# A change to a kernel

A Trainium2 kernel in raw Bass. Each change is traced through the code before it is run; then its result is given, and at the end why.

## The inputs

From the reference program:

~~~python
kernel_name = 'mk_conv_attn_hybrid_d2_conv_nhwc384_r4_f24f1f'
~~~

The reference program's inputs, by name, type and shape:

~~~text
x: float32 [32, 16, 16, 96]
L0_conv_w_qkv: float32 [96, 288]
L0_conv_b_qkv: float32 [288]
L0_conv_w_proj: float32 [96, 96]
L0_conv_b_proj: float32 [96]
L1_attn_qkv_w: float32 [96, 288]
L1_attn_qkv_b: float32 [288]
L1_attn_proj_w: float32 [96, 96]
L1_attn_proj_b: float32 [96]
L1_attn_lambda_k1: float32 [12, 8]
L1_attn_lambda_v1: float32 [12, 8]
L1_attn_lambda_k2: float32 [12, 8]
L1_attn_lambda_v2: float32 [12, 8]
L1_ffn_gate_w: float32 [96, 4]
L1_ffn_gate_b: float32 [4]
L1_ffn_w1: float32 [4, 96, 384]
L1_ffn_b1: float32 [4, 384]
L1_ffn_w2: float32 [4, 384, 96]
L1_ffn_b2: float32 [4, 96]
~~~

## The kernel

This version passes the check below. Parts that the changes do not touch are left out, as marked.

~~~python
from contextlib import ExitStack
import math
import numpy as np
import concourse.bass as bass
from concourse import mybir
F32 = mybir.dt.float32
F32R = mybir.dt.float32r
I32 = mybir.dt.int32
BF16 = mybir.dt.bfloat16
ALU = mybir.AluOpType
ACT = mybir.ActivationFunctionType
AX = mybir.AxisListType
B, HI, WI, C = 32, 16, 16, 96
WS = 8
NH, HD = 12, 8
T = WS * WS
TP = 2 * T
IM = 2
NB = B // IM
NI = HI * WI // TP
NP = IM * NI
N = IM * HI * WI
NIT = HI * WI
NW = N // T
# ... lines 25 to 31 stand in the diff
SCALE = HD ** -0.5
LAMBDA_INIT = 0.8 - 0.6 * math.exp(-0.3)
GN_EPS, LN_EPS = 1e-5, 1e-5
NE, HID = 4, 4 * C
CH = HID // 128
FT = 512
NFT = NB * N // FT
FP = FT // TP
NPA = NB * NP
# ... lines 41 to 46 stand in the diff
            return ctx.enter_context(nc.sbuf_tensor(name, shape, dt))
        def sem(name):
            return ctx.enter_context(nc.semaphore(name))
        ident = sb("ident", [128, 128])
        group_mean = sb("group_mean", [C, C])
        head_of = sb("head_of", [C, NH])
        head_rows = sb("head_rows", [NH, C])
# ... lines 54 to 60 left out
        minus_half = sb("minus_half", [128, NP])
        ln_eps = sb("ln_eps", [128, NP])
# ... lines 63 to 70 stand in the diff
        wproj1 = sb("wproj1", [C, C])
        bproj1 = sb("bproj1", [C + 1, C])
# ... lines 73 to 76 left out
        lam_in = sb("lam_in", [NH, 4, HD])
        lam_prod = sb("lam_prod", [NH, 2, HD])
        lam_sum = sb("lam_sum", [NH, 2])
        lam_exp = sb("lam_exp", [NH, 2])
        lam_dif = sb("lam_dif", [NH, 1])
        lam_keep = sb("lam_keep", [NH, 1])
# ... lines 83 to 87 left out
        h2T_all = sb("h2T_all", [C + 1, NB * N])
        scores = sb("scores", [128, NPA, NE])
        parts_room = sb("parts_room", [128, 2, PARTS * N // 2])
        parts = [parts_room[0:C, n, :].bitcast(BF16).rearrange("c (a n) -> c a n", a=PARTS) for n in range(2)]
        rest_room = sb("rest_room", [128, 2, N])
# ... lines 93 to 97 left out
        g_max, g_sum, g_rsum = [parts_room[:, 1, at:at + NPA] for at in range(2 * NPA * NE, 2 * NPA * NE + 3 * NPA, NPA)]
# ... lines 99 to 101 left out
        def sb1(name, shape, dt=F32):
            return phase1.enter_context(nc.sbuf_tensor(name, shape, dt))
        x_in = [sb1(f"x_in{u}", [128, NP, C]) for u in range(2)]
        x_res = [sb1(f"x_res{u}", [128, NP, C]) for u in range(2)]
        xT = sb1("xT", [C, N])
# ... lines 107 to 111 left out
        gn_spread = sb1("gn_spread", [C, IM])
        gn_var = sb1("gn_var", [C, IM])
# ... lines 114 to 121 stand in the diff
        probs = [sb1(f"probs{p}", [128, HP, TP]) for p in range(2)]
        o_sb = sb1("o_sb", [C, IM, 2 * NIT])
        o_rden = sb1("o_rden", [128, NI * NH])
        o_norm = sb1("o_norm", [128, NP * NH, HD])
        oT_sb = sb1("oT_sb", [C + 1, N])
# ... lines 127 to 132 left out
        h1T = [sb1(f"h1T{u}", [C + 1, N]) for u in range(2)]
# ... lines 134 to 144 left out
        h2T = sb1("h2T", [C + 1, N])
# ... lines 146 to 153 left out
        out_sb = [sb(f"out_sb{u}", [128, FP, C]) for u in range(2)]
        mix_dram = nc.dram_tensor("mix_dram", [NPA, NE, 128], F32, kind="Internal").ap()
        parts_dram = nc.dram_tensor("parts_dram", [2, 2, PARTS, C, N], BF16, kind="Internal").ap()
        ps = ctx.enter_context(nc.psum_tensor("ps", [128, 8, 512], F32))
        FRONT, TAIL_A, TAIL_B, OUT_B = 0, 1, 2, 7
        S_BANKS, P_BANKS = 3, 5
# ... lines 160 to 163 left out
        v_ps = ps[:, FRONT, 0:NW * HP * HD].rearrange("p (w a d) -> p w a d", w=NW, d=HD)
        s_ps = ps[:, S_BANKS:S_BANKS + 2, 0:HP * T].rearrange("p b (h s) -> p b h s", s=T)
        pT_ps = ps[:, P_BANKS:P_BANKS + 2, 0:3 * TP]
        max_ps = ps[KROWS:KROWS + MROWS, P_BANKS, 3 * TP:3 * TP + TP // 2].bitcast(BF16)
        o_ps = ps[0:C, OUT_B, :]
        oT1_ps = ps[:, TAIL_A, 0:NI * NH * 16].rearrange("p (h d) -> p h d", d=16)
# ... lines 170 to 172 left out
        kv_ps = [ps[:, bank, 0:NI * 2 * C].rearrange("p (q c) -> p q c", q=NI) for bank in (TAIL_A, TAIL_B)]
# ... lines 174 to 184 left out
        lam_loaded = sem("lam_loaded")
        weights_loaded = sem("weights_loaded")
        experts_loaded = sem("experts_loaded")
        x_loaded = [sem(f"x_loaded{u}") for u in range(2)]
        parts_stored = sem("parts_stored")
        packed_loaded = sem("packed_loaded")
        mix_stored = sem("mix_stored")
        mix_loaded = [sem(f"mix_loaded{u}") for u in range(2)]
        out_stored = [sem(f"out_stored{u}") for u in range(2)]
        pool_const = sem("pool_const")
        zeros_set = sem("zeros_set")
# ... lines 196 to 204 left out
        lam_col_copied = sem("lam_col_copied")
        wq1T_copied = sem("wq1T_copied")
# ... lines 207 to 213 stand in the diff
        gn_stat_step = sem("gn_stat_step")
        gn_stats_ready = sem("gn_stats_ready")
# ... lines 216 to 230 left out
        k_ready = sem("k_ready")
        k_part1 = sem("k_part1")
# ... lines 233 to 239 stand in the diff
        neg_max_ready = sem("neg_max_ready")
        max_part1 = sem("max_part1")
# ... lines 242 to 244 left out
        shifted_ready = sem("shifted_ready")
# ... lines 246 to 281 left out
        h2T_kept = sem("h2T_kept")
# ... lines 283 to 301 left out
        out_ready = sem("out_ready")
        blk = ctx.enter_context(nc.Block())
# ... lines 304 to 310 stand in the diff
            return k + (u + n) // 2, (u + n) % 2
        def flat_weights(n):
            pattern = ("p e n -> p (e n)", "p e c n -> p (e c n)")[n]
            parts_of = (up_parts, down_parts)[n]
            return [v.rearrange(pattern) for v in ((up_w, down_w)[n], parts_of[0][:], parts_of[1][:])]
        def schedule(eng, iteration, also=None):
            def one(b):
# ... lines 318 to 320 left out
            for b in range(2):
                one(b)
            with eng.Fori(1, NB // 2 - 1) as k:
                for u in range(2):
                    iteration(k, u, True, True, True, True, True)
            for b in range(NB - 2, NB + 1):
                one(b)
        @blk.sync
        def _(sp):
            def load(dst, src, s):
# ... lines 331 to 361 stand in the diff
            load_block(x_in[1], 0, 1, x_loaded[1])
            for n, a in enumerate((lk1, lv1, lk2, lv2)):
# ... lines 364 to 373 stand in the diff
            load(wqkv1[C:C + 1, :], b1a.rearrange("(a n) -> a n", a=1), weights_loaded)
            load(wproj1[:, :], wp1, weights_loaded)
            load(gate_w[0:C, :], gw, weights_loaded)
            load(gate_w[C:C + 1, :], gb.rearrange("(a n) -> a n", a=1), weights_loaded)
            sp.wait_ge(zeros_set, 3)
            load(bproj1[C:C + 1, :], bp1.rearrange("(a n) -> a n", a=1), weights_loaded)
            pack(0, 0)
            def fetch(k, u):
                met(sp)
                sp.wait_ge(x_kept, nth(k, u) - 2)
                sp.wait_ge(xT_ready, nth(k, u) - 2)
                load_block(x_in[u], k, u, x_loaded[u])
# ... lines 386 to 388 left out
            load(up_w[0:C, :, :], ew1.rearrange("e c n -> c e n"), experts_loaded)
            load(up_w[C:C + 1, :, :], eb1.rearrange("(a e) n -> a e n", a=1), experts_loaded)
            load(down_w[:, :, :, :].rearrange("p e c n -> p (e c) n"),
                 ew2.rearrange("e (c p) n -> p (e c) n", p=128), experts_loaded)
            sp.dma_start(down_b[:, :], eb2.rearrange("e n -> n e"), allow_slow_non_contiguous=True)\
                .then_inc(experts_loaded, 16)
            with sp.Fori(1, NB // 2 - 1) as k:
# ... lines 396 to 400 left out
            def store_mix(half):
                sp.wait_ge(mixT_copied, half + 1)
                sp.dma_start(mix_dram[half * NPA // 2:(half + 1) * NPA // 2, :, :].rearrange("t e n -> (t e) n"),
                             mixT[:, half, :]).then_inc(mix_stored, 16)
                sp.wait_ge(mix_stored, 16 * (half + 1))
            def load_mix(t, u):
                src = mix_dram[bass.ds(t * FP, FP), :, :].rearrange("(a t) e n -> a (t e n)", a=1)
                load(mix_rows[u][:, :, :, :].rearrange("p t e n -> p (t e n)"), src.broadcast_to([C, FP * NE * 128]),
# ... lines 409 to 421 stand in the diff
            for u in range(2):
                sp.wait_ge(scaled_step, 7 * (u + 1))
# ... lines 424 to 426 left out
            with sp.Fori(1, NFT // 2 - 1) as k:
                for u in range(2):
                    sp.wait_ge(scaled_step, 7 * nth(k, u))
                    load_mix(2 * k + u + 2, u)
                    store(k, u)
# ... lines 432 to 438 stand in the diff
            pool.memset(group_mean[:, :], 1.0 / GC).then_inc(pool_const, 1)
            pool.memset(head_of[:, :], 1.0).then_inc(pool_const, 1)
            pool.memset(head_rows[:, :], 1.0).then_inc(pool_const, 1)
            pool.memset(block[:, :], 1.0).then_inc(pool_const, 1)
            pool.memset(lower[:, :, :], 1.0).then_inc(pool_const, 1)
# ... lines 444 to 451 stand in the diff
            pool.affine_select(out=ident[:, :], in_=ident[:, :], compare_op=ALU.not_equal, fill=1.0, base=0,
                               pattern=[[-1, 128]], channel_multiplier=1).then_inc(pool_const, 1)
            groups = group_mean[:, :].rearrange("p (g c) -> p g c", c=GC)
            blocks = block[:, :].rearrange("p (h d) -> p h d", d=HD)
            keep(group_mean, groups, [[-GC, C // GC], [0, GC]], 0, 1, 0)
            keep(head_of, head_of[:, :], [[-HD, NH]], 0, 1, 0)
# ... lines 458 to 471 stand in the diff
            pool.memset(h1T[0][C:C + 1, :], 1.0).then_inc(consts_ready, 1)
            pool.memset(h1T[1][C:C + 1, :], 1.0).then_inc(consts_ready, 1)
            pool.memset(h2T[C:C + 1, :], 1.0).then_inc(consts_ready, 1)
            pool.memset(head_keys[:, :, :, :], 0.0).then_inc(kpad_step, 1)
# ... lines 476 to 482 stand in the diff
                pool.tensor_tensor(gn_rstd[:, :], gn_var[:, :], minus_half[0:C, 0:IM], ALU.pow)\
# ... lines 484 to 493 left out
            def input_parts(t, u):
                first, second = in_parts[u]
                pool.wait_ge(in_part1, t + 1)
                pool.tensor_tensor(second[:, :], h2T_all[:, bass.ds(t * FT, FT)], first[:, :].bitcast(F32),
                                   ALU.subtract).then_inc(in_part2, 1)
            def iteration(k, u, norm, project, attend, tail_a, tail_b):
                if project:
# ... lines 501 to 510 left out
                    ln_rstd(*after(k, u, -1), ln1_mv, ln1_var, ln1_rstd, ln1_mv_ready, ln1_var_ready, ln1_rstd_ready)
# ... lines 512 to 524 stand in the diff
            schedule(pool, iteration, lambda: (weight_second_part(0), weight_second_part(1)))
            iteration(NB // 2, 1, False, False, False, False, True)
            with pool.Fori(1, NFT // 2) as k:
                for u in range(2):
                    input_parts(2 * k + u, u)
# ... lines 530 to 536 stand in the diff
                last.then_inc(xT_ready, 1)
            def gmean(k, u):
# ... lines 539 to 549 left out
            def v_proj(k, u, half):
                pe.wait_ge(k_rest, nth(k, u))
                if half:
                    pe.wait_ge(v_copied, 2 * nth(k, u) - 1)
                wv = wqkv0[:, 2 * C:3 * C].rearrange("p (a b d) -> p a b d", b=2, d=HD)
                for w in range(half * NWI, (half + 1) * NWI):
                    for odd in range(2):
                        last = pe.matmul(v_ps[odd * T:(odd + 1) * T, w, :, :], xh[u][:, w * T:(w + 1) * T],
                                         wv[:, :, odd, :], start=True, stop=True)
                last.then_inc(v_ready, 1)
# ... lines 560 to 574 stand in the diff
                pe.wait_ge(max_part2, done + 1)
                pe.wait_ge(probs_ready, done)
                pe.transpose(max_ps, neg_max_parts[:, :], ident_b[:, :]).then_inc(max_ready, 1)
# ... lines 578 to 591 stand in the diff
                pe.wait_ge(probs_ready, done + 1)
                pe.wait_ge(v_copied, 2 * (2 * k + u) + p // NI + 1)
                if p % NI == 0:
                    pe.wait_ge(o_copied, IM * (2 * k + u) + p // NI)
                for w2 in range(2):
                    w = 2 * p + w2
                    at = (w % NWI) * T
                    for hp in range(HP):
                        g, r = hp % 3, hp // 3
                        last = pe.matmul(o_ps[g * VW:(g + 1) * VW, r * NIT + at:r * NIT + at + T],
                                         v_heads[u][:, w, hp, :], probs[p % 2][:, hp, w2 * T:(w2 + 1) * T],
                                         start=True, stop=True)
                last.then_inc(pv_done, 1)
            def oT1(k, u, im):
# ... lines 606 to 609 left out
                elif not (is_first(k) and u == 0):
                    pe.wait_ge(feat_ready, done - 1)
                for p in range(NI):
# ... lines 613 to 616 left out
            def oT2(k, u):
                pe.wait_ge(o_norm_ready, IM * nth(k, u))
                for p in range(NP):
                    last = pe.transpose(oT2_ps[:, p * TP:(p + 1) * TP],
                                        o_norm[:, p * NH:(p + 1) * NH, :].rearrange("p h d -> p (h d)"), ident[:, :])
# ... lines 622 to 633 left out
            def kv(k, u, im):
# ... lines 635 to 637 left out
                for p in range(NI):
                    at = (im * NI + p) * TP
                    last = pe.matmul(kv_ps[im][:, p, :], h1T[u][:, at:at + TP], wqkv1[:, C:3 * C],
                                     start=True, stop=True)
                last.then_inc(kv_ready, 1)
            def attn_sum(k, u):
                pe.wait_ge(feat_ready, IM * nth(k, u))
                for im in range(IM):
                    for p in range(NI):
                        f = feat[:, im * NI + p, :]
                        last = pe.matmul(attn_ps[:, im, :], f[:, C:2 * C], f[:, 0:C], start=p == 0, stop=p == NI - 1)
# ... lines 649 to 657 left out
            def y1(k, u):
                pe.wait_ge(fold_copied, nth(k, u))
                for p in range(NP):
                    last = pe.matmul(y1_ps[:, p, :], h1T[u][:, p * TP:(p + 1) * TP], fold_w[:, p // NI, :],
# ... lines 662 to 668 left out
            def gate(k, u):
                pe.wait_ge(h2T_copied, nth(k, u))
                for p in range(NP):
                    last = pe.matmul(gate_ps[:, p, :], h2T[:, p * TP:(p + 1) * TP], gate_w[:, :],
# ... lines 673 to 678 left out
            def up(t, u, n):
# ... lines 680 to 682 left out
                if is_first(t) and n == 0:
                    pe.wait_ge(weight_part2, 2)
                if n >= 4 or not is_first(t):
# ... lines 686 to 688 left out
            def iteration(k, u, norm, project, attend, tail_a, tail_b):
                n, j, a, b = after(k, u, 2), after(k, u, 1), after(k, u, -1), after(k, u, -2)
                def when(there, step, *args):
                    if there:
                        step(*args)
                when(attend, scores_of, k, u, 0)
                when(tail_b, kv, *b, 1)
                when(project, v_proj, *j, 0)
# ... lines 697 to 700 left out
                when(project, v_proj, *j, 1)
# ... lines 702 to 724 left out
                when(tail_a, h1_transpose, *a)
                when(tail_b, gate, *b)
# ... lines 727 to 733 stand in the diff
            pe.wait_ge(consts_ready, 6)
            pe.wait_ge(wqk0_ready, 1)
# ... lines 736 to 753 left out
            def down(t, n):
                e, c = n // CH, n % CH
                pe.wait_ge(hidden_part2, t * NE * CH + n + 1)
                if c == 0 and (e >= 2 or not is_first(t)):
# ... lines 758 to 761 left out
            def final(t, u):
                pe.wait_ge(scaled_step, 7 * (t + 1))
                if not is_first(t):
# ... lines 765 to 768 left out
            def mix_transpose(half):
                pe.wait_ge(g_mix_ready, half + 1)
                pe.transpose(mixT_ps, g_mix[:, half * 128:(half + 1) * 128], ident[:, :]).then_inc(mixT_ready, 1)
# ... lines 772 to 806 left out
            with pe.Fori(1, NFT // 2) as k:
                for u in range(2):
                    tile(2 * k + u, u, False)
            for n in range(NE * CH - LAG, NE * CH):
                down(NFT - 1, n)
            final(NFT - 1, 1)
        @blk.scalar
        def _(act):
# ... lines 815 to 829 left out
            def copy_v(k, u, half):
                act.wait_ge(v_ready, 2 * (2 * k + u) + half + 1)
                if not is_first(k):
                    act.wait_ge(pv_done, NP * (nth(k, u) - 2))
                ws = slice(half * NWI, (half + 1) * NWI)
                for odd in range(2):
                    last = act.activation(v_heads[u][odd * T:(odd + 1) * T, ws, :, odd * 16:odd * 16 + HD],
                                          v_ps[odd * T:(odd + 1) * T, ws, :, :], ACT.Copy)
                last.then_inc(v_copied, 1)
            def pack_max(k, u, p):
                act.wait_ge(max_ready, NP * (2 * k + u) + p + 1)
                act.activation(q_packed[u][KROWS:KROWS + MROWS, :, p * TP:(p + 1) * TP],
                               max_ps.unsqueeze(1).broadcast_to([MROWS, HP, TP]), ACT.Copy).then_inc(max_packed, 1)
            def exp_probs(k, u, p):
                done = NP * (2 * k + u) + p
                act.wait_ge(shifted_ready, done + 1)
                if not (is_first(k) and u == 0 and p < 2):
                    act.wait_ge(pv_done, done - 1)
                act.activation(probs[p % 2][:, :, :].rearrange("p (b h) t -> p b (h t)", b=2), pT_ps, ACT.Exp,
                               scale=SCALE).then_inc(probs_ready, 1)
            def copy_o(k, u, im):
                done = IM * (2 * k + u) + im
                act.wait_ge(pv_done, NI * (done + 1))
                if not (is_first(k) and u == 0):
# ... lines 854 to 859 left out
            def copy_h1T(k, u):
                act.wait_ge(h1T_ready, nth(k, u))
                if not is_first(k):
# ... lines 863 to 869 stand in the diff
            def exp_kv(k, u, im):
                done = IM * (2 * k + u) + im
                act.wait_ge(kv_neg_ready, done + 1)
                act.wait_ge(feat_ready, IM * (2 * k + u))
                pairs = slice(im * NI, (im + 1) * NI)
# ... lines 875 to 879 left out
            def copy_h2T(k, u):
                act.wait_ge(h2T_ready, nth(k, u))
                act.wait_ge(gate_ready, nth(k, u) - 1)
                act.wait_ge(h2T_kept, nth(k, u) - 1)
                act.activation(h2T[0:C, :], h2T_ps, ACT.Copy).then_inc(h2T_copied, 1)
# ... lines 885 to 891 stand in the diff
            def exp_gate(group):
                act.wait_ge(g_shift_ready, group + 1)
                pairs = GATE_GROUPS[group]
                act.activation(g_exp[:, pairs, :], g_shift[:, pairs, :], ACT.Exp).then_inc(g_exp_ready, 1)
            def iteration(k, u, norm, project, attend, tail_a, tail_b):
                n, j, a, b = after(k, u, 2), after(k, u, 1), after(k, u, -1), after(k, u, -2)
                drained = tail_a and not attend
                def when(there, step, *args):
                    if there:
                        step(*args)
                when(tail_a, exp_probs, *a, 3)
                when(tail_b, exp_kv, *b, 0)
                when(project, second_part, *j, 0)
                when(project, second_part, *j, 1)
                when(project, copy_v, *j, 0)
                when(tail_b, exp_kv, *b, 1)
                when(attend, pack_max, k, u, 0)
                when(project, copy_v, *j, 1)
# ... lines 910 to 921 left out
                when(project, keep_x, *j)
# ... lines 923 to 946 left out
            def tile(t, u):
                for n in range(NE * CH):
                    act.wait_ge(up_ready, t * NE * CH + n + 1)
                    if n >= 4 or not is_first(t):
# ... lines 951 to 953 left out
                    if is_first(t) and n == 1:
                        copy_aproj(*last_block)
                    if is_first(t) and n == 7:
# ... lines 957 to 959 left out
                    if n == 3 and not (isinstance(t, int) and (t == 0 or t == NFT - 1)):
# ... lines 961 to 965 left out
            act.wait_ge(h2T_kept, NB)
            tile(1, 1)
            with act.Fori(1, NFT // 2 - 1) as k:
                for u in range(2):
                    tile(2 * k + u, u)
            tile(NFT - 2, 0)
            tile(NFT - 1, 1)
        @blk.vector
        def _(dve):
# ... lines 975 to 984 left out
            def gn_spread_of(k, u):
# ... lines 986 to 990 left out
                dve.tensor_tensor(gn_sq[:, :], gn_dif[:, :], gn_dif[:, :], ALU.mult).then_inc(gn_sq_ready, 1)
# ... lines 992 to 996 left out
            def gn_apply(k, u):
                dve.wait_ge(gn_rstd_ready, nth(k, u))
                if not is_first(k):
                    dve.wait_ge(v_ready, 2 * (nth(k, u) - 2))
                for im in range(IM):
                    cols = slice(im * NIT, (im + 1) * NIT)
                    last = dve.tensor_scalar(xh[u][0:C, cols], xT[:, cols], gn_mean[:, im:im + 1],
                                             gn_rstd[:, im:im + 1], ALU.subtract, ALU.mult)
                last.then_inc(xh_ready, 1)
            def rest_of(k, u, s):
                dve.wait_ge((q_part1, k_part1)[s], nth(k, u))
# ... lines 1008 to 1022 stand in the diff
                dve.wait_ge(max_part2, done)
                dve.tensor_reduce(neg_max[:, :].rearrange("p (b h) -> p b h", b=2), s_ps, AX.X, ALU.max, negate=True)\
                    .then_inc(neg_max_ready, 1)
            def max_parts(k, u, p):
# ... lines 1027 to 1029 left out
                dve.tensor_copy(neg_max_parts[:, 0:NH], neg_max[:, :]).then_inc(max_part1, 1)
                dve.wait_ge(max_part1, done + 1)
                dve.tensor_tensor(neg_max_parts[:, NH:2 * NH], neg_max[:, :], neg_max_parts[:, 0:NH], ALU.subtract)\
                    .then_inc(max_part2, 1)
            def normalise(k, u, im):
                done = IM * (2 * k + u) + im
                dve.wait_ge(oT1_ready, done + 1)
                dve.reciprocal(o_rden[:, :], oT1_ps[:, :, HD]).then_inc(o_rden_ready, 1)
                dve.wait_ge(o_rden_ready, done + 1)
                dve.wait_ge(oT2_ready, nth(k, u) - 1)
                dve.tensor_tensor(o_norm[:, im * NI * NH:(im + 1) * NI * NH, :], oT1_ps[:, :, 0:HD],
                                  o_rden[:, :].unsqueeze(2).broadcast_to([128, NI * NH, HD]), ALU.mult)\
# ... lines 1042 to 1055 left out
            def norm1(k, u):
                dve.wait_ge(ln1_rstd_ready, nth(k, u))
                dve.wait_ge(h1T_ready, nth(k, u) - 1)
                for p in range(NP):
                    last = dve.tensor_scalar(h1[:, p, :], t1[u][:, p, :], ln1_mv[:, p, 0:1], ln1_rstd[:, p:p + 1],
                                             ALU.subtract, ALU.mult)
                last.then_inc(h1_ready, 1)
            def kv_negative(k, u, im):
# ... lines 1064 to 1066 left out
                dve.tensor_scalar(kv_neg[:, im * NI:(im + 1) * NI, :], kv_ps[im], 0.0, None, ALU.min)\
                    .then_inc(kv_neg_ready, 1)
            def features(k, u, im):
                pairs = slice(im * NI, (im + 1) * NI)
# ... lines 1071 to 1074 left out
            def mask_attn(k, u):
                dve.wait_ge(attn_ready, nth(k, u))
                dve.wait_ge(aproj_ready, nth(k, u) - 1)
                dve.tensor_tensor(attn_sb[:, :, :], attn_ps, attn_mask[:, :].unsqueeze(1).broadcast_to([C, IM, C]),
                                  ALU.mult).then_inc(attn_masked, 1)
            def copy_fold(k, u):
                dve.wait_ge(fold_ready, nth(k, u))
                dve.wait_ge(y1_ready, nth(k, u) - 1)
                dve.tensor_tensor(fold_w[:, :, :], fold_ps, bproj1[:, :].unsqueeze(1).broadcast_to([C + 1, IM, C]),
                                  ALU.add).then_inc(fold_copied, 1)
            def residual2(k, u):
                pair = (2 * k + u) * NP
                dve.wait_ge(y1_ready, nth(k, u))
                dve.tensor_tensor(t2_all[:, bass.ds(pair, NP), :], y1_ps, t1[u][:, :, :], ALU.add).then_inc(t2_ready, 1)
                met(dve)
                dve.wait_ge(t2_ready, nth(k, u))
                for p in range(NP):
                    last = dve.bn_stats(ln2_stats[:, p, :], t2_all[:, bass.ds(pair + p, 1), :].rearrange("p a c -> p (a c)"))
# ... lines 1093 to 1098 left out
            def norm2(k, u):
# ... lines 1100 to 1102 left out
                for p in range(NP):
                    last = dve.tensor_scalar(h2[:, p, :],
                                             t2_all[:, bass.ds(pair + p, 1), :].rearrange("p a c -> p (a c)"),
                                             ln2_mv[:, p, 0:1], ln2_rstd[:, p:p + 1], ALU.subtract, ALU.mult)
                last.then_inc(h2_ready, 1)
            def copy_gate(k, u):
                dve.wait_ge(gate_ready, nth(k, u))
                dve.tensor_copy(scores[:, bass.ds((2 * k + u) * NP, NP), :], gate_ps).then_inc(gate_copied, 1)
# ... lines 1111 to 1115 left out
            def over_experts(v):
                return v.unsqueeze(2).broadcast_to([*v.shape, NE])
# ... lines 1118 to 1123 left out
            def gate_softmax(group):
# ... lines 1125 to 1128 left out
                link(dve.tensor_tensor(g_prob[:, pairs, :], g_exp[:, pairs, :], over_experts(g_rsum[:, pairs]),
                                       ALU.mult))
            def gate_compare(group):
                pairs = GATE_GROUPS[group]
                prob = g_prob[:, pairs, :]
                others = prob.unsqueeze(2).broadcast_to([*prob.shape[:2], NE, NE])
                own = prob.unsqueeze(3).broadcast_to([*prob.shape[:2], NE, NE])
                link(dve.tensor_tensor(g_above[:, pairs, :, :], others, own, ALU.is_gt))
                link(dve.tensor_tensor(g_equal[:, pairs, :, :], others, own, ALU.is_equal))
            def gate_rank(group):
# ... lines 1139 to 1141 left out
                low = lower[:, :, :].rearrange("p a b -> p (a b)").unsqueeze(1).broadcast_to(list(ge.shape))
                link(dve.tensor_tensor(ge, ge, low, ALU.mult))
                link(dve.tensor_tensor(ga, ga, ge, ALU.add))
                link(dve.tensor_reduce(g_rank[:, pairs, :], g_above[:, pairs, :, :], AX.X, ALU.add))
            def gate_shares(group):
                pairs = GATE_GROUPS[group]
                mix = g_mix[:, :].rearrange("p (n e) -> p n e", e=NE)[:, pairs, :]
                link(dve.scalar_tensor_tensor(mix, g_rank[:, pairs, :], 1.5, g_prob[:, pairs, :], ALU.is_lt, ALU.mult))
# ... lines 1150 to 1152 left out
                dve.tensor_tensor(mix, mix, over_experts(g_rsum[:, pairs]), ALU.mult).then_inc(g_mix_ready, 1)
            def copy_mix(half):
                dve.wait_ge(mixT_ready, half + 1)
                dve.tensor_copy(mixT[:, half, :], mixT_ps).then_inc(mixT_copied, 1)
            def iteration(k, u, norm, project, attend, tail_a, tail_b):
                n, j, a, b = after(k, u, 2), after(k, u, 1), after(k, u, -1), after(k, u, -2)
                drained = tail_a and not attend
                def when(there, step, *args):
                    if there:
                        step(*args)
# ... lines 1163 to 1185 left out
                when(tail_b, norm2, *b)
                when(attend, max_parts, k, u, 3)
# ... lines 1188 to 1198 stand in the diff
            dve.wait_ge(setup_step, 2)
            for u in range(2):
# ... lines 1201 to 1212 stand in the diff
                                       wqkv0[:, s * C:(s + 1) * C].rearrange("p (a b d) -> p b d a", b=2, d=HD))
            last.then_inc(wqk0_ready, 1)
# ... lines 1215 to 1218 left out
            dve.tensor_tensor(offsets_sq[:, :], offsets_f[:, :], offsets_f[:, :], ALU.mult).then_inc(offs_sq_ready, 1)
            dve.wait_ge(lam_loaded, 16 * 4)
            dve.tensor_tensor(lam_prod[:, :, :], lam_in[:, 0:4:2, :], lam_in[:, 1:4:2, :], ALU.mult)\
# ... lines 1222 to 1237 left out
            dve.wait_ge(gauss_ready, 1)
            dve.scalar_tensor_tensor(attn_mask[:, :], gauss[:, :], lam_col[:, 0:1], block[:, :], ALU.mult, ALU.mult)\
# ... lines 1240 to 1246 stand in the diff
            def mix_expert(t, k, u, e):
                acc = y_acc[u][:, :].rearrange("p (t n) -> p t n", n=TP)
# ... lines 1249 to 1254 left out
                dve.scalar_tensor_tensor(acc if e == 0 else scaled,
                                         down_ps[e % 2].rearrange("p (t n) -> p t n", n=TP), down_b[:, e:e + 1],
                                         mix_rows[u][:, :, e, :], ALU.add, ALU.mult).then_inc(scaled_step, 1)
                if e:
                    dve.wait_ge(scaled_step, 7 * t + 2 * e)
                    dve.tensor_tensor(acc, acc, scaled, ALU.add).then_inc(scaled_step, 1)
                    dve.wait_ge(scaled_step, 7 * t + 2 * e + 1)
# ... lines 1262 to 1268 stand in the diff
                dve.wait_ge(hidden_part1, t * NE * CH + n + 1)
                dve.wait_ge(hidden_ready, t * NE * CH + n + 1)
                if n >= 4 or not is_first(t):
# ... lines 1272 to 1313 left out
            with dve.Fori(1, NFT // 2) as k:
                for u in range(2):
                    tile(2 * k + u, k, u, False)
            mix_expert(NFT - 1, NFT // 2 - 1, 1, NE - 1)
            finish_tile(NFT - 1, NFT // 2 - 1, 1)
# ... lines 1319 to 1335 left out
~~~

## The check

Each version is built for the chip and then run in the instruction-level simulator with its race detector on. The run must end, and the outputs must be finite and agree with the reference within bounds. A version can fail by a data race, a semaphore race, a deadlock, NaN or inf, wrong values, a read of memory that it has not written, or a refusal by the build. The simulator fills memory that was never written with NaN and refuses most reads of bytes that still belong to an earlier tile. The race detector takes semaphore waits and drains, with what follows from them, as order. Queue order serves between TensorE's matmuls and transposes, except in the row-tile case below; on another engine it does not order a compute instruction's write after an earlier compute instruction's read, whatever the distance. It also counts as data races, when nothing orders them, two engines on one PSUM bank and 32-partition quadrant, reads included; two matmuls from different row tiles of one tiling mode into one bank and quadrant; and two Pool instructions in which different Q7 cores both read or both write the same 16 partitions, the cores being counted from each operand's start partition. A wait on an engine's compute instruction covers its earlier compute instructions. Most reads of SBUF or PSUM bytes last written under another tensor's name are refused, padding included.

## Change 1, to the kernel above

~~~diff
--- before.py
+++ after.py
@@ -25,7 +25,8 @@
 NWI = NIT // T
 HP = NH // 2
 PARTS = 3
-SLOTS = 6
+PRODUCTS = ((0, 0), (0, 1), (0, 2), (1, 0), (1, 1), (2, 0))
+SLOTS = len(PRODUCTS)
 KROWS = 2 * SLOTS * HD
 MROWS = 2 * NH
 GC = C // 32
@@ -41,6 +42,7 @@
 LAG = 3
 GATE_GROUPS = (slice(0, NPA - 2 * NP), slice(NPA - 2 * NP, NPA))
 VW = 32
+X_LOADS = 4
 def build(nc, x, w0, b0, wp0, bp0, w1a, b1a, wp1, bp1, lk1, lv1, lk2, lv2, gw, gb, ew1, eb1, ew2, eb2, out):
     with ExitStack() as ctx:
         def sb(name, shape, dt=F32):
@@ -63,8 +65,7 @@
         wqkv0 = sb("wqkv0", [C + 1, 3 * C])
         wqk0 = sb("wqk0", [C + 1, 2, C])
         ident_b = sb("ident_b", [128, 128], BF16)
-        pair_rows = sb("pair_rows", [KROWS, 2])
-        head_keys = sb("head_keys", [MROWS, HP, 2, T], BF16)
+        head_keys = sb("head_keys", [MROWS, 2, HP, T], BF16)
         wproj0 = sb("wproj0", [C + 1, C])
         wqkv1 = sb("wqkv1", [C + 1, 3 * C])
         wq1T = sb("wq1T", [C, C + 1])
@@ -114,8 +115,7 @@
         gn_rstd = sb1("gn_rstd", [C, IM])
         xh = [sb1(f"xh{u}", [C + 1, N]) for u in range(2)]
         q_packed = [sb1(f"q_packed{u}", [KROWS + MROWS, HP, N], BF16) for u in range(2)]
-        k_packed = sb1("k_packed", [KROWS, HP, N], BF16)
-        k_split = [sb1(f"k_split{u}", [KROWS + MROWS, HP, NW, 2, T], BF16) for u in range(2)]
+        k_split = [sb1(f"k_split{u}", [KROWS + MROWS, 2, HP, NW, T], BF16) for u in range(2)]
         v_heads = [sb1(f"v_heads{u}", [128, NW, HP, VW]) for u in range(2)]
         neg_max = sb1("neg_max", [128, NH])
         neg_max_parts = sb1("neg_max_parts", [128, MROWS], BF16)
@@ -207,7 +207,6 @@
         wqk0_ready = sem("wqk0_ready")
         kpad_step = sem("kpad_step")
         kpad_loaded = sem("kpad_loaded")
-        h2T_ones = sem("h2T_ones")
         ident_ready = sem("ident_ready")
         xT_ready = sem("xT_ready")
         xT_copied = sem("xT_copied")
@@ -233,7 +232,7 @@
         k_rest = sem("k_rest")
         k_part2 = sem("k_part2")
         k_part3 = sem("k_part3")
-        k_split_ready = sem("k_split_ready")
+        k_cleared = sem("k_cleared")
         v_ready = sem("v_ready")
         v_copied = sem("v_copied")
         scores_ready = sem("scores_ready")
@@ -304,7 +303,7 @@
         def nth(k, u):
             return 2 * k + u + 1
         def met(eng):
-            eng.wait_ge(pool_const, 22)
+            eng.wait_ge(pool_const, 19)
         def is_first(t):
             return isinstance(t, int) and t == 0
         def after(k, u, n):
@@ -331,31 +330,28 @@
                 sp.dma_start(dst, src).then_inc(s, 16)
             def load_block(dst, k, u, s):
                 for im in range(IM):
-                    for wr in range(NI):
-                        for wc in range(2):
-                            src = x[bass.ds(IM * (2 * k + u) + im, 1), wr * WS:(wr + 1) * WS, wc * WS:(wc + 1) * WS, :]
-                            load(dst[wc * T:(wc + 1) * T, im * NI + wr, :], src.rearrange("b i j c -> (b i) j c"), s)
+                    for wc in range(NI):
+                        src = x[bass.ds(IM * (2 * k + u) + im, 1), :, wc * WS:(wc + 1) * WS, :]
+                        load(dst[:, im * NI + wc, :], src.rearrange("b i j c -> (b i) j c"), s)
             def pack(k, u):
                 n = nth(k, u)
                 for s, part3 in enumerate((q_part3, k_part3)):
-                    if s == 1:
-                        if not is_first(k):
-                            sp.wait_ge(shifted_ready, NP * (n - 2))
-                        if not (is_first(k) and u == 0):
-                            sp.wait_ge(k_split_ready, n - 1)
                     sp.wait_ge(part3, n)
                     sp.dma_start(parts_dram[u, s, :, :, :].rearrange("a c n -> c a n"), parts[s][:, :, :])\
                         .then_inc(parts_stored, 16)
+                if not is_first(k):
+                    sp.wait_ge(shifted_ready, NP * (n - 2))
+                else:
+                    sp.wait_ge(k_cleared, u + 1)
                 sp.wait_ge(parts_stored, 32 * n)
-                half = SLOTS * HD
-                for s, dst in enumerate((q_packed[u], k_packed)):
-                    for part, slot, count in ((0, 0, 3), (1, 3, 2), (2, 5, 1)):
-                        for odd in range(2):
-                            src = parts_dram[u, s, :, odd * C // 2:(odd + 1) * C // 2, :]\
-                                .rearrange("a (d h) n -> a d (h n)", d=HD)
-                            src = src[part:part + 1].broadcast_to([count, HD, HP * N]) if s == 0 else src[0:count]
-                            at = odd * half + slot * HD
-                            load(dst[at:at + count * HD, :, :].rearrange("p h n -> p (h n)"), src, packed_loaded)
+                q_src, k_src = [parts_dram[u, s, :, :, :].rearrange("a (e h) n -> a e (h n)", h=HP) for s in range(2)]
+                for slot, (q_part, k_part) in enumerate(PRODUCTS):
+                    at = slot * 2 * HD
+                    load(q_packed[u][at:at + 2 * HD, :, :].rearrange("p h n -> p (h n)"), q_src[q_part], packed_loaded)
+                    for odd in range(2):
+                        own = slice(at + odd * HD, at + (odd + 1) * HD)
+                        load(k_split[u][own, odd, :, :, :].rearrange("p h w s -> p (h w s)"),
+                             k_src[k_part, odd * HD:(odd + 1) * HD, :], packed_loaded)
             load_block(x_in[0], 0, 0, x_loaded[0])
             load(wqkv0[0:C, :], w0, wqkv0_loaded)
             load(wqkv0[C:C + 1, :], b0.rearrange("(a n) -> a n", a=1), wqkv0_loaded)
@@ -364,10 +360,9 @@
                 load(lam_in[:, n, :], a, lam_loaded)
             sp.wait_ge(kpad_step, 3)
             for u in range(2):
-                for hp in range(HP):
-                    one = head_keys[:, hp, :, :].rearrange("p b s -> p (b s)").unsqueeze(1)
-                    load(k_split[u][KROWS:KROWS + MROWS, hp, :, :, :].rearrange("p w b s -> p w (b s)"),
-                         one.broadcast_to([MROWS, NW, 2 * T]), kpad_loaded)
+                for w in range(NW):
+                    load(k_split[u][KROWS:KROWS + MROWS, :, :, w, :].rearrange("p b h s -> p (b h) s"),
+                         head_keys[:, :, :, :].rearrange("p b h s -> p (b h) s"), kpad_loaded)
             load(wproj0[0:C, :], wp0, weights_loaded)
             load(wproj0[C:C + 1, :], bp0.rearrange("(a n) -> a n", a=1), weights_loaded)
             load(wqkv1[0:C, :], w1a, weights_loaded)
@@ -409,13 +404,11 @@
                      mix_loaded[u])
             def store(k, u):
                 sp.wait_ge(out_ready, nth(k, u))
-                for im in range(2):
-                    for wc in range(2):
-                        for wr in range(2):
-                            dst = out[bass.ds(2 * (2 * k + u) + im, 1), wr * WS:(wr + 1) * WS,
-                                      wc * WS:(wc + 1) * WS, :]
-                            sp.dma_start(dst.rearrange("b i j c -> (b i) j c"),
-                                         out_sb[u][wc * T:(wc + 1) * T, im * NI + wr, :]).then_inc(out_stored[u], 16)
+                for im in range(IM):
+                    for wc in range(NI):
+                        dst = out[bass.ds(IM * (2 * k + u) + im, 1), :, wc * WS:(wc + 1) * WS, :]
+                        sp.dma_start(dst.rearrange("b i j c -> (b i) j c"), out_sb[u][:, im * NI + wc, :])\
+                            .then_inc(out_stored[u], 16)
             store_mix(0)
             load_mix(0, 0)
             load_mix(1, 1)
@@ -432,7 +425,7 @@
             for u in range(2):
                 store(NFT // 2 - 1, u)
             for u in range(2):
-                sp.wait_ge(out_stored[u], 16 * 8 * (NFT // 2))
+                sp.wait_ge(out_stored[u], 16 * X_LOADS * (NFT // 2))
         @blk.gpsimd
         def _(pool):
             pool.memset(ident[:, :], 0.0).then_inc(pool_const, 1)
@@ -444,8 +437,7 @@
             pool.iota(offsets[:, :], pattern=[[-1, C]], base=0, channel_multiplier=1).then_inc(pool_const, 1)
             pool.memset(minus_half[:, :], -0.5).then_inc(pool_const, 1)
             pool.memset(ln_eps[:, :], LN_EPS).then_inc(pool_const, 1)
-            pool.memset(pair_rows[:, :], 1.0).then_inc(pool_const, 1)
-            pool.wait_ge(pool_const, 10)
+            pool.wait_ge(pool_const, 9)
             def keep(t, view, pattern, base, mult, n):
                 pool.affine_select(out=view, in_=view, compare_op=ALU.is_ge, fill=0.0, base=base,
                                    pattern=pattern, channel_multiplier=mult).then_inc(pool_const, 1)
@@ -458,14 +450,12 @@
             keep(head_rows, head_rows[:, :], [[1, C]], 0, -HD, 0)
             keep(block, blocks, [[-HD, NH], [0, HD]], 0, 1, 0)
             keep(lower, lower[:, :, :], [[1, NE], [-1, NE]], -1, 0, 0)
-            keep(pair_rows, pair_rows[:, 0:1], [[0, 1]], KROWS // 2 - 1, -1, 0)
-            keep(pair_rows, pair_rows[:, 1:2], [[0, 1]], -KROWS // 2, 1, 0)
-            pool.wait_ge(pool_const, 18)
+            pool.wait_ge(pool_const, 15)
             keep(group_mean, groups, [[GC, C // GC], [0, GC]], GC - 1, -1, 0)
             keep(head_of, head_of[:, :], [[HD, NH]], HD - 1, -1, 0)
             keep(head_rows, head_rows[:, :], [[-1, C]], HD - 1, HD, 0)
             keep(block, blocks, [[HD, NH], [0, HD]], HD - 1, -1, 0)
-            pool.wait_ge(pool_const, 22)
+            pool.wait_ge(pool_const, 19)
             pool.memset(xh[0][C:C + 1, :], 1.0).then_inc(consts_ready, 1)
             pool.memset(xh[1][C:C + 1, :], 1.0).then_inc(consts_ready, 1)
             pool.memset(oT_sb[C:C + 1, :], 1.0).then_inc(consts_ready, 1)
@@ -476,7 +466,7 @@
             for part in range(2):
                 pool.wait_ge(kpad_step, part + 1)
                 pool.affine_select(out=head_keys[:, :, :, :], in_=head_keys[:, :, :, :], compare_op=ALU.not_equal,
-                                   fill=1.0, base=-part * NH, pattern=[[-2, HP], [-1, 2], [0, T]],
+                                   fill=1.0, base=-part * NH, pattern=[[-1, 2], [-2, HP], [0, T]],
                                    channel_multiplier=1).then_inc(kpad_step, 1)
             def gn_rstd_of(k, u):
                 pool.wait_ge(gn_var_ready, nth(k, u))
@@ -512,13 +502,12 @@
                 if tail_b:
                     kb, ub = after(k, u, -2)
                     pool.wait_ge(h2T_copied, nth(kb, ub))
-                    pool.tensor_copy(h2T_all[0:C, bass.ds((2 * kb + ub) * N, N)], h2T[0:C, :]).then_inc(h2T_kept, 1)
+                    pool.tensor_copy(h2T_all[:, bass.ds((2 * kb + ub) * N, N)], h2T[:, :]).then_inc(h2T_kept, 1)
             def weight_second_part(n):
                 w, first, second = flat_weights(n)
                 pool.wait_ge(weight_part1, n + 1)
                 pool.tensor_tensor(second, w, first.bitcast(F32), ALU.subtract).then_inc(weight_part2, 1)
             gn_rstd_of(0, 0)
-            pool.memset(h2T_all[C:C + 1, :], 1.0).then_inc(h2T_ones, 1)
             third_part(0, 0, 0)
             third_part(0, 0, 1)
             gn_rstd_of(0, 1)
@@ -530,7 +519,7 @@
         @blk.tensor
         def _(pe):
             def x_transpose(k, u):
-                pe.wait_ge(x_loaded[u], 16 * 2 * NP * (k + 1))
+                pe.wait_ge(x_loaded[u], 16 * X_LOADS * (k + 1))
                 pe.wait_ge(v_copied, 2 * (nth(k, u) - 1))
                 for p in range(NP):
                     last = pe.transpose(xT_ps[:, p * TP:(p + 1) * TP], x_in[u][:, p, :], ident[:, :])
@@ -560,15 +549,14 @@
             def scores_of(k, u, p):
                 done = NP * (2 * k + u) + p
                 if p == 0:
-                    pe.wait_ge(k_split_ready, nth(k, u))
-                    pe.wait_ge(packed_loaded, 16 * 12 * nth(k, u))
+                    pe.wait_ge(packed_loaded, 16 * 3 * SLOTS * nth(k, u))
                 pe.wait_ge(neg_max_ready, done)
-                for w2 in range(2):
-                    w = 2 * p + w2
-                    for hp in range(HP):
+                for hp in range(HP):
+                    for w2 in range(2):
+                        w = 2 * p + w2
                         last = pe.matmul(s_ps[w2 * T:(w2 + 1) * T, hp // 3, 2 * (hp % 3):2 * (hp % 3) + 2, :],
                                          q_packed[u][0:KROWS, hp, w * T:(w + 1) * T],
-                                         k_split[u][0:KROWS, hp, w, :, :], start=True, stop=True)
+                                         k_split[u][0:KROWS, :, hp, w, :], start=True, stop=True)
                 last.then_inc(scores_ready, 1)
             def max_transpose(k, u, p):
                 done = NP * (2 * k + u) + p
@@ -578,14 +566,15 @@
             def shifted_scores(k, u, p):
                 pe.wait_ge(max_packed, NP * (2 * k + u) + p + 1)
                 if is_first(k) and u == 0 and p == 0:
-                    pe.wait_ge(kpad_loaded, 16 * 2 * HP)
+                    pe.wait_ge(kpad_loaded, 16 * 2 * NW)
                 for hp in range(HP):
                     for w2 in range(2):
                         w = 2 * p + w2
                         at = (hp % 3) * TP + w2 * T
-                        last = pe.matmul(pT_ps[:, hp // 3, at:at + T],
-                                         k_split[u][:, hp, w, :, :].rearrange("p b s -> p (b s)"),
-                                         q_packed[u][:, hp, w * T:(w + 1) * T], start=True, stop=True)
+                        for odd in range(2):
+                            last = pe.matmul(pT_ps[odd * T:(odd + 1) * T, hp // 3, at:at + T],
+                                             k_split[u][:, odd, hp, w, :],
+                                             q_packed[u][:, hp, w * T:(w + 1) * T], start=True, stop=True)
                 last.then_inc(shifted_ready, 1)
             def pv(k, u, p):
                 done = NP * (2 * k + u) + p
@@ -727,7 +716,7 @@
                 when(norm, k_proj, *n)
                 when(attend, shifted_scores, k, u, 3)
                 when(tail_a, kv, *a, 0)
-            pe.wait_ge(pool_const, 22)
+            pe.wait_ge(pool_const, 19)
             x_transpose(0, 0)
             gmean(0, 0)
             gvar(0, 0)
@@ -863,7 +852,7 @@
                     act.wait_ge(y1_ready, nth(k, u) - 2)
                 act.activation(h1T[u][0:C, :], h1T_ps, ACT.Copy).then_inc(h1T_copied, 1)
             def keep_x(k, u):
-                act.wait_ge(x_loaded[u], 16 * 2 * NP * (k + 1))
+                act.wait_ge(x_loaded[u], 16 * X_LOADS * (k + 1))
                 if not is_first(k):
                     act.wait_ge(t1_ready, nth(k, u) - 2)
                 act.activation(x_res[u][:, :, :], x_in[u][:, :, :], ACT.Copy).then_inc(x_kept, 1)
@@ -885,7 +874,6 @@
             def input_part(t, u):
                 if is_first(t):
                     act.wait_ge(h2T_kept, 2)
-                    act.wait_ge(h2T_ones, 1)
                 if not (isinstance(t, int) and t < 2):
                     act.wait_ge(up_ready, (t - 1) * NE * CH)
                 act.activation(in_parts[u][0][:, :], h2T_all[:, bass.ds(t * FT, FT)], ACT.Copy).then_inc(in_part1, 1)
@@ -1008,15 +996,6 @@
                 dve.wait_ge((q_part3, k_part3)[s], nth(k, u) - 1)
                 dve.tensor_tensor(rest[s][:, :], qk_ps, parts[s][:, 0, :], ALU.subtract)\
                     .then_inc((q_rest, k_rest)[s], 1)
-            def split_keys(k, u):
-                dve.wait_ge(packed_loaded, 16 * 12 * nth(k, u))
-                if not is_first(k):
-                    dve.wait_ge(shifted_ready, NP * (nth(k, u) - 2))
-                src = k_packed[:, :, :].rearrange("p h (w s) -> p (h w) s", s=T)
-                dst = k_split[u][0:KROWS, :, :, :, :].rearrange("p h w b s -> p (h w) b s")
-                for odd in range(2):
-                    last = dve.tensor_scalar(dst[:, :, odd, :], src, pair_rows[:, odd:odd + 1], None, ALU.mult)
-                last.then_inc(k_split_ready, 1)
             def maxima(k, u, p):
                 done = NP * (2 * k + u) + p
                 dve.wait_ge(scores_ready, done + 1)
@@ -1188,11 +1167,13 @@
                 when(tail_a, norm1, *a)
                 when(drained, gate_rank, 0)
                 when(norm, rest_of, *n, 0)
-                when(project, split_keys, *j)
                 when(tail_b, copy_gate, *b)
                 when(drained, gate_shares, 0)
                 when(norm, rest_of, *n, 1)
                 when(tail_a, kv_negative, *a, 0)
+            def clear_keys(u):
+                dve.memset(k_split[u][0:KROWS, :, :, :, :].rearrange("p b h w s -> p (b h w s)").bitcast(F32), 0.0)\
+                    .then_inc(k_cleared, 1)
             for u in range(2):
                 dve.memset(v_heads[u][:, :, :, :], 0.0).then_inc(setup_step, 1)
             dve.memset(bproj1[:, :], 0.0).then_inc(zeros_set, 1)
@@ -1201,12 +1182,14 @@
                 for odd in range(2):
                     last = dve.memset(v_heads[u][odd * T:(odd + 1) * T, :, :, odd * 16 + HD:odd * 16 + HD + 1], 1.0)
                 last.then_inc(zeros_set, 1)
-            dve.wait_ge(pool_const, 22)
+            clear_keys(0)
+            dve.wait_ge(pool_const, 19)
             gn_stats_of(0, 0)
             gn_spread_of(0, 0)
             gn_var_of(0, 0)
             dve.wait_ge(consts_ready, 6)
             gn_apply(0, 0)
+            clear_keys(1)
             dve.wait_ge(wqkv0_loaded, 32)
             for s in range(2):
                 last = dve.tensor_copy(wqk0[:, s, :].rearrange("p (b d a) -> p b d a", b=2, d=HD),
@@ -1240,7 +1223,6 @@
                 .then_inc(setup_step, 1)
             dve.wait_ge(setup_step, 6)
             rest_of(0, 1, 0)
-            split_keys(0, 0)
             rest_of(0, 1, 1)
             schedule(dve, iteration)
             dve.wait_ge(experts_loaded, 16 * 4)
@@ -1262,7 +1244,7 @@
             def finish_tile(t, k, u):
                 dve.wait_ge(final_ready, t + 1)
                 if not isinstance(t, int) or t >= 2:
-                    dve.wait_ge(out_stored[u], 16 * 8 * k)
+                    dve.wait_ge(out_stored[u], 16 * X_LOADS * k)
                 dve.tensor_tensor(out_sb[u][:, :, :], final_ps, t2_all[:, bass.ds(t * FP, FP), :], ALU.add)\
                     .then_inc(out_ready, 1)
             def hidden_rest(t, n):
~~~

### Trace

1. The hunks in order.
- `PRODUCTS` and `SLOTS = len(PRODUCTS)`, which is still 6. `X_LOADS = 4`.
- `pair_rows` and `k_packed` go. `head_keys` and `k_split` put the odd axis before hp.
- `h2T_ones` and `k_split_ready` go, and `k_cleared` comes. `pool_const` falls from 22 to 19.
- `load_block` and `store` make 4 DMAs of 128 tokens where there were 8 of 64.
- `pack` loads straight into `k_split[u]`, and its waits are rebuilt.
- The kpad loads run per w.
- The Pool copy into `h2T_all` takes all C+1 rows.
- `scores_of` and `shifted_scores` index the new layout, the second with M=64.
- `split_keys` goes, and `clear_keys` comes.

2. Do the Pool counts close? Memsets and iota before the first wait now give 9. The ident select and five `keep` calls give 15, and four more give 19. All three waits agree.

3. Is the new token order consistent? With NI=2, pair im*2+wc takes 16 rows by 8 columns: partition i*8+j. Rows 0-7 are one window and rows 8-15 another, so each 64-partition half is still one window. `store` uses the same map. IM*NI=4 DMAs match `X_LOADS` in `x_transpose`, `keep_x`, `finish_tile` and the final wait.

4. Do the packed bytes match? `wqk0` columns are (b d a), so DRAM channel = (odd*8+d)*6+hp. Viewed as `(e h)`, e is odd*8+d. Slot 0 of q fills rows 0-15, and slot 5 rows 80-95. K for odd=1 in slot 5 goes to rows 88-95 of the odd=1 plane. The product pairs equal the old 3/2/1 pattern. The opposite plane must be zero.

5. Who writes that zero? `clear_keys(u)` covers rows 0-95: 2*6*8*64 = 6144 bf16, or 3072 words, aligned and in SBUF. SP waits `k_cleared` for 1 at block 0 and for 2 at block 1, and both increments are in order on one engine. Later packs rewrite only their own planes, so the zeros stay. Rows 96-119 come from the kpad loads: 2*NW = 16 DMAs, and the wait is 16*2*8. That is whole.

6. Does `head_keys` select the right head? The zero of p - 12*part - b - 2h is head 2h+b. Scores column (hp//3)*6+2*(hp%3)+odd is also 2hp+odd. These agree.

7. PSUM: `shifted_scores` writes partitions 0-63 and 64-127 of banks 5 and 6 with K=120 from partition 0, so there is one row tile and only column tiles differ. Every matmul has start=True and nothing accumulates, so clearing bits is harmless. In `scores_of` only the order changes, and each output stays within 384 columns of a bank.

8. `h2T_all` row 96: its ones now come from `h2T[C]`, a Pool memset. The copying Pool instruction may use another core for that row, and the Trainium skill's GPSIMD page says consecutive Pool instructions are no barrier. The copy waits `h2T_copied`, an ACT step that follows PE work issued after `pe.wait_ge(consts_ready, 6)`. Six memsets include `h2T`, so order is carried. ACT then waits `h2T_kept` before reading.

9. Buffers in `pack`: may the loads overwrite `k_split[u]` while it is read? Pack n waits `shifted_ready` NP*(n-2), and same-u block n-2 is then finished on PE. `parts_dram[u]` is overwritten only after the q/k projections for n, which PE issues behind the `scores_of` that awaited the loads of n-2. Data order on the buffers closes.

10. What of the semaphore `packed_loaded`? One semaphore serves every block. Each pack adds 6*3 = 18 DMAs, 288, and PE waits `16 * 3 * SLOTS * nth(k, u)`: 288, 576, 864. The count itself is right. A wait for 288*n is sound only if no load of pack n+1 can be in flight before pack n has landed.

11. What ordered packs before? The removed `sp.wait_ge(k_split_ready, n - 1)` did: `split_keys` for n-1 had waited for the full `packed_loaded` count of n-1. Both are gone. The new waits before the loads of n are part3 of n, `shifted_ready` NP*(n-2) (or `k_cleared`) and `parts_stored` 32*n.

12. First trip, n=2: does any of these imply that pack 1 landed? `k_cleared` 2 comes from DVE setup after `gn_apply(0, 0)`. Part3 of block 1 comes from ACT `second_part(*j)` and Pool `third_part`. ACT runs `second_part` before `pack_max(0,0,0)`, the first printed ACT step of that iteration that depends on scores. Pool's `iteration` opens with `if project:`. The rests come from DVE's prologue, where `split_keys(0, 0)` used to stand. No printed link runs through PE's wait for 288.

13. Middle trip, block i+2 (n=i+3): its second and third parts are made at the head of iteration i+1. `shifted_ready` NP*(i+1) is met at the end of iteration i. PE's wait for pack n-1 is at the head of iteration i+1, in `scores_of(i+1, 0)`. Nothing printed puts that wait before SP's issue of pack n.

14. Could `fetch` close it? `fetch` waits `x_kept` nth-2, and ACT's `keep_x(*j)` stands after `pack_max(k,u,0)`. Fetching block i+4 before pack of i+2 would imply the scores of i+1, hence its loads. Fetching i+3 before it implies only the loads of block i. The calls in lines 386-388 and 396-400 are left out. The printed `pack(0, 0)` stands ahead of every fetch, so its position shows no fetch-first rule. On the printed lines the order is not established.

15. Does queue order on SP help? The Trainium skill's DMA page says completion is not FIFO per issuing engine, and that two DMAs in flight on one semaphore let a later one's increments fill an earlier count. So `packed_loaded >= 288` could be met with, say, 17 DMAs of pack 1 and one of pack 2.

16. Deadlock: `clear_keys` depends on nothing from `pack`, and the moved `shifted_ready` wait sits no earlier than before. No cycle appears.

17. Weighing: layout, counts, zeros and PSUM use hold. The lost edge from pack n-1's completion to pack n's issue is the one fault, on a semaphore shared across blocks and reached already at block 1. A semaphore race on `packed_loaded` is the forecast; the reservation is the unseen place of the `fetch` calls.

Verdict before the run: it fails with a semaphore race (chance of passing: 27 in 100).

### Result

The version failed with a semaphore race.

~~~text
SemaphoreRace: SP (I-129) increments semaphore 107:packed_loaded from 288 to 304 and is not ordered after PE (I-733)'s wait for it >= 288, which can be met by SP (I-99) (incremented it to 32), SP (I-100) (incremented it to 48), SP (I-101) (incremented it to 64), SP (I-102) (incremented it to 80), SP (I-103) (incremented it to 96), SP (I-104) (incremented it to 112), SP (I-105) (incremented it to 128), SP (I-106) (incremented it to 144), SP (I-107) (incremented it to 160), SP (I-108) (incremented it to 176), SP (I-109) (incremented it to 192), SP (I-110) (incremented it to 208), SP (I-111) (incremented it to 224), SP (I-112) (incremented it to 240), SP (I-113) (incremented it to 256), SP (I-114) (incremented it to 272), SP (I-115) (incremented it to 288) and also by SP (I-100) (incremented it to 48), SP (I-101) (incremented it to 64), SP (I-102) (incremented it to 80), SP (I-103) (increme
~~~

## Trying a fix

Step 11 found it. SP's I-129 takes `packed_loaded` from 288 to 304, pack 2's first increment, unordered after PE I-733's wait for 288 in `scores_of`. The message is cut. One SP wait for pack n-1 restores the edge that removing `k_split_ready` lost, also for `parts_dram` reuse.

~~~diff
--- before.py
+++ after.py
@@ -345,4 +345,5 @@
                     sp.wait_ge(k_cleared, u + 1)
                 sp.wait_ge(parts_stored, 32 * n)
+                sp.wait_ge(packed_loaded, 16 * 3 * SLOTS * (n - 1))
                 q_src, k_src = [parts_dram[u, s, :, :, :].rearrange("a (e h) n -> a e (h n)", h=HP) for s in range(2)]
                 for slot, (q_part, k_part) in enumerate(PRODUCTS):
~~~

Before pack n issues a load, SP has seen all 288*(n-1) increments, so each new increment follows those that PE's wait counted. At n=1 the wait is for 0. The awaited DMAs are already issued and need nothing later, so no deadlock arises. The remaining risk is a data race in left-out lines that had leaned on the removed `split_keys` waits; the printed buffer orders hold, so a pass is likely. Chance of passing: 85 in 100.

The patched version passed the check.

The run confirms that SP's wait for the earlier pack's full count removes the race; no chip ran the patched version. It cures the fault and gives up overlap between consecutive packs' loads. Two semaphores, one per u, with the `scores_of` wait counted per u, should keep it. On "also for `parts_dram` reuse": `k_proj` for block i+2 follows `scores_of` for block i on PE, but without SP's new wait that path rests on the `packed_loaded` count that raced.

## Why change 1 failed

The rule is the check's: an increment that a `>=` wait did not count, but that can stand in for one it counted, must be ordered after the wait or after the increments that it counted. The Trainium skill's DMA page agrees on the danger: two DMAs in flight on one semaphore can fill each other's counts. Before the change, `split_keys` waited for the full `packed_loaded` count of its block, and SP's wait for `k_split_ready` of n - 1 carried that to the next pack.

A chip is exposed too: the DMA page reports stale reads on trn2 from such sharing. This kernel's failing version was not run on one.

The trace in hindsight. The forecast was right. Steps 10 to 12 decided it, and they hold. Step 9's "Data order on the buffers closes" goes too far for `parts_dram`: the order it cites runs through the `packed_loaded` wait in `scores_of`, and so is only as sound as that count.

Recounted: 2*6*8*64 = 6144, 9 + 6 + 4 = 19, 16 kpad DMAs, six `consts_ready` memsets; all agree with the code. Steps 13 and 14 rest partly on left-out lines, the `fetch` calls among them. The message settles the doubt for the first trip; later trips are not separately shown, and the patched version covers them with a wait for `16 * 3 * SLOTS * (n - 1)` in every pack. Step 15's 17-plus-one case is the trace's own example: the printed part of the message names no increment above 288 among those that can meet the wait.

To carry over. When a change removes a consumer whose completion wait also held back the producer's next DMA batch, check that the increments of that batch still come after the earlier batch's full count on the semaphore they share, or after the remaining consumer's wait for it.
